# A change to a kernel

A Trainium2 kernel in raw Bass. Each change is traced through the code before it is run; then its result is given, and at the end why.

## The inputs

From the reference program:

~~~python
kernel_name = 'mk_adaln_d2_jaxref_r8_fe24c0'
~~~

The reference program's inputs, by name, type and shape:

~~~text
L0_attn_x: float32 [4, 1024, 128]
L0_attn_W_attn: float32 [128, 384]
L0_attn_b_attn: float32 [384]
L0_attn_W_proj: float32 [128, 128]
L0_attn_b_proj: float32 [128]
L0_ffn_gate_w: float32 [8, 128]
L0_ffn_experts_gate_up: float32 [8, 352, 128]
L0_ffn_experts_down: float32 [8, 128, 176]
L0_ffn_shared_gate_w: float32 [352, 128]
L0_ffn_shared_up_w: float32 [352, 128]
L0_ffn_shared_down_w: float32 [128, 352]
L0_ffn_shared_expert_gate_w: float32 [1, 128]
L0_c: float32 [4, 128]
L0_wmod: float32 [128, 768]
L1_attn_in_W: float32 [128, 128]
L1_attn_in_b: float32 [128]
L1_attn_log_dt: float32 [128]
L1_attn_C: float32 [128, 32, 2]
L1_attn_log_A_real: float32 [128, 32]
L1_attn_A_imag: float32 [128, 32]
L1_attn_D_skip: float32 [128]
L1_attn_glu_W: float32 [256, 128]
L1_attn_glu_b: float32 [256]
L1_attn_out_W: float32 [128, 128]
L1_attn_out_b: float32 [128]
L1_ffn_Wg: float32 [8, 128]
L1_ffn_W1: float32 [8, 352, 128]
L1_ffn_W2: float32 [8, 352, 128]
L1_ffn_W3: float32 [8, 128, 352]
L1_c: float32 [4, 128]
L1_wmod: float32 [128, 768]
~~~

## The kernel

This version passes the check below. Parts that the changes do not touch are left out, as marked.

~~~python
from contextlib import ExitStack
import numpy as np
import concourse.bass as bass
from concourse import mybir
F32 = mybir.dt.float32
BF16 = mybir.dt.bfloat16
U32 = mybir.dt.uint32
ALU = mybir.AluOpType
ACT = mybir.ActivationFunctionType
AX = mybir.AxisListType
P = 128
NB, T, C = 4, 1024, 128
TOK = NB * T
NT = TOK // P
TPB = T // P
ST = 512
NH, HD = 16, 8
# ... lines 18 to 36 left out
def after(eng, sem, n):
    if not (isinstance(n, int) and n <= 0):
        eng.wait_ge(sem, n)
def staged(eng, count, *stages, unroll=2):
    deep = max(delay for delay, f in stages)
# ... lines 42 to 48 left out
class Work:
    pass
# ... lines 51 to 69 left out
def front_phase(nc, w, d, m):
    with ExitStack() as ctx:
        sb = lambda n, s, t=F32: ctx.enter_context(nc.sbuf_tensor(n, s, t))
        ps = lambda n, s, t=F32: ctx.enter_context(nc.psum_tensor(n, s, t))
# ... lines 74 to 90 left out
        pT, pq = ps("pT", [P, ST]), ps("pq", [P, 4, ST])
# ... lines 92 to 108 left out
        with nc.Block() as block:
            @block.sync
            def _(sp):
# ... lines 112 to 115 left out
                def rope_part(u):
                    sp.dma_start(w.rope[:, :, u * ST:(u + 1) * ST], d.rope[:, :, u * ST:(u + 1) * ST]).then_inc(rope_in[u], 16)
# ... lines 118 to 180 left out
            def _(dve):
# ... lines 182 to 184 left out
                def statistics(b):
                    dve.wait_ge(x_in[b], 16)
                    batch_statistics(nc, link, w, b).then_inc(var_done, 1)
                def shifts(b):
                    dve.wait_ge(root_done, b + 1)
                    t = tiles_of(b)
                    link(v.reciprocal(w.rstd[:, t], w.t1[:, t]))
                    v.scalar_tensor_tensor(out=shift[:, t], in0=w.mean[:, t], scalar=-1.0, in1=w.rstd[:, t], op0=ALU.mult,
                                           op1=ALU.mult).then_inc(shifted, 1)
# ... lines 194 to 216 left out
                def turned(s):
# ... lines 218 to 222 left out
                    for n in range(4):
                        dve.wait_ge(qk_ps, 4 * s + n + 1)
                        v.scalar_tensor_tensor(out=raw[u][:, n, :], in0=pq[:, n, :], scalar=w.bqk[:, n:n + 1],
                                               in1=w.rope[:, n // 2, u * ST:(u + 1) * ST], op0=ALU.add, op1=ALU.mult).then_inc(qk_out, 1)
# ... lines 227 to 282 left out
            def _(act):
                def root(b):
                    act.wait_ge(var_done, b + 1)
                    of_batch = w.t1[:, b * TPB:(b + 1) * TPB]
                    nc.scalar.activation(of_batch, of_batch, ACT.Sqrt).then_inc(root_done, 1)
                def norm(s):
                    act.wait_ge(shifted, s // 2 + 1)
                    after(act, tr_done, s - 1)
                    for j in range(4):
                        t = 4 * s + j
                        ins = nc.scalar.activation(xn[s % 2][:, j, :], w.x[:, t, :], ACT.Identity, bias=shift[:, t:t + 1],
                                                   scale=w.rstd[:, t:t + 1])
                    ins.then_inc(norm_done, 1)
                def modulate(s):
# ... lines 297 to 300 left out
                    nc.scalar.activation(hT[s % 2][:], pT[:], ACT.Identity, bias=w.mod[:, 0, s // 2:s // 2 + 1],
                                         scale=w.mod[:, 1, s // 2:s // 2 + 1]).then_inc(h_done, 1)
# ... lines 303 to 359 left out
                def transpose(s):
                    pe.wait_ge(norm_done, s + 1)
                    after(pe, h_done, s)
                    for j in range(4):
                        ins = nc.tensor.transpose(pT[:, j * C:(j + 1) * C], xn[s % 2][:, j, :], w.ident[:])
                    ins.then_inc(tr_done, 1)
# ... lines 366 to 485 left out
def behind(t, m):
# ... lines 487 to 506 left out
def load_quad(sp, w, d, t):
    b, quad, buf = t // NQ, t % NQ, w.qk[t % 4]
    row = 0
    for n, rows in enumerate((3, 2, 1)):
        for side, term, step in ((0, n, 0), (1, 0, C * T)):
            for s in range(2):
# ... lines 513 to 515 left out
                sp.dma_start(buf[lo:lo + rows * HD, side].rearrange("p x t -> p (x t)"), src).then_inc(w.qk_in[t % 4], 16)
        row += rows
def attention_phase(nc, w, d):
    with ExitStack() as ctx:
        sb = lambda n, s, t=F32: ctx.enter_context(nc.sbuf_tensor(n, s, t))
        ps = lambda n, s, t=F32: ctx.enter_context(nc.psum_tensor(n, s, t))
# ... lines 522 to 539 left out
        places = w.powr[:].rearrange("p a g l -> p (a g l)")
# ... lines 541 to 565 left out
        with nc.Block() as block:
# ... lines 567 to 720 left out
            def _(act):
# ... lines 722 to 726 left out
                for t in range(NQUAD):
                    for m, units in enumerate(TITEMS):
# ... lines 729 to 735 left out
                        nc.scalar.activation(prob[:, at:at + len(units), 0:n], slot_of(t, m)[:, :, 0:n], ACT.Exp,
                                             scale=float(HD) ** -0.5).then_inc(exp_done, 1)
# ... lines 738 to 743 left out
            def _(dve):
# ... lines 745 to 797 left out
                for t in range(NQUAD + 1):
                    for m in range(NTI):
                        ring(behind(t, m))
NE = 8
SI = 352
# ... lines 803 to 811 stand in the diff
GU = 2 * P + 112
def chunks_of(width):
    return {176: [128, 48], 352: [128, 128, 96]}[width]
def weights_parts(nc, w, d, layer, ctx, banks_of, freed):
# ... lines 816 to 827 stand in the diff
    ahead = 1 - layer
    place = lambda e: 0 if e == NE else e + ahead
    def load(sp, e):
        if e == NE:
            u, srcs, dn_src = WB, (d.sg, d.su), d.sd
        else:
            u, srcs, dn_src = e % WB, [a[e] for a in ups], down[e]
            if e >= WB:
                sp.wait_ge(w_tr, place(e - WB) + 1)
        if layer == 0 and e < NE:
            sp.wait_ge(zeroed, 1)
            sp.dma_start(rows[u][:, 0:2], srcs[0].rearrange("(k r) c -> r k c", k=2)[0:P]).then_inc(w_in[u], 16)
            sp.dma_start(rows[u][0:48, 2], srcs[0][I + P:2 * I]).then_inc(w_in[u], 16)
            sp.dma_start(rows[u][64:112, 2], srcs[0][P:I]).then_inc(w_in[u], 16)
        else:
            for k, src in enumerate(srcs):
                sp.dma_start(rows[u][:, k], src.rearrange("(n p) c -> p n c", p=R)).then_inc(w_in[u], 16)
        sp.dma_start(dn[u][:, 0:dn_src.shape[1]], dn_src).then_inc(w_in[u], 16)
    def transposes(pe, e):
        u, nk, width = (WB, 2, SI) if e == NE else (e % WB, NK, I)
        pe.wait_ge(w_in[u], 16 * (4 if layer == 0 and e < NE else nk + 1) * (1 if e == NE else e // WB + 1))
        freed(pe, e, w_out)
        up, bank = banks_of(e)
# ... lines 851 to 862 left out
    def copies(act, e):
        nk, width = (2, SI) if e == NE else (NK, I)
        act.wait_ge(w_tr, place(e) + 1)
        if layer == 0 and e < NE:
            act.wait_ge(down_zeroed, 1)
        up, bank = banks_of(e)
# ... lines 869 to 883 left out
def route_parts(nc, w, d, layer, ctx, bank, gate):
# ... lines 885 to 896 left out
    sb = lambda n, s, t=F32: ctx.enter_context(nc.sbuf_tensor(f"{n}_{layer}", s, t))
# ... lines 898 to 902 left out
    ex = sb("ex", [P, NT, 8])
    den = sb("den", [P, NT])
    idx = sb("idx", [P, NT, 8], U32)
    idf = sb("idf", [P, NT, 2])
# ... lines 907 to 914 left out
    shift = sb("shift", [P, NT]) if layer == 1 else None
# ... lines 916 to 918 left out
    ge, jump = sb("ge", [P, MOST, NE]), sb("jump", [P, MOST, NE])
# ... lines 920 to 926 stand in the diff
    lg_ps, lg_out, sub_done, ex_done = sem("lg_ps"), sem("lg_out"), sem("sub_done"), sem("ex_done")
    counted, rank_in, ranked, slots_done = sem("counted"), sem("rank_in"), sem("ranked"), sem("slots_done")
    tails_set, tails_out, done_set = sem("tails_set"), sem("tails_out"), sem("done_set")
    g_ps, s_done, hid_done, d_ps, sh_out = sem("g_ps"), sem("s_done"), sem("hid_done"), sem("d_ps"), sem("sh_out")
# ... lines 931 to 936 stand in the diff
        pg, pd = bank[:, 2:6].rearrange("p (u k) t -> p u k t", k=2), bank[:, 6:8]
# ... lines 938 to 963 left out
    load_weights, transpose_weights, copy_weights, clear_rows, w_read, w_copied = weights_parts(nc, w, d, layer, ctx, banks_of, weights_freed)
# ... lines 965 to 978 left out
    def tail(sp, e):
        if e == 0:
            sp.wait_ge(tails_set, 1)
        at = sp.value_load(w.tail[0:1, e:e + 1], min_val=0, max_val=XROWS - P)
        sp.dma_start(d.xg[layer][bass.ds(at, P), :], w.empty[:, e]).then_inc(tails_out, 16)
    def gpsimd_part(pool):
        if layer == 0:
            clear_rows(pool)
        for k in range(2):
            nc.gpsimd.iota(w.h[k][:, :, C:C + 1].bitcast(U32), pattern=[[2, NT], [0, 1]], base=k,
                           channel_multiplier=2 * NT).then_inc(ids_set, 1)
        pool.wait_ge(ids_set, 2)
    def scatter(pool, n):
        t, k = divmod(n, 2)
        b = t // TPB
        if n % (2 * TPB) == 0:
            pool.wait_ge(h_kept, b + 1)
            pool.wait_ge(slots_done, b + 1)
        nc.gpsimd.indirect_dma_start(out=d.xg[layer], out_offset=bass.IndirectOffsetOnAxis(ap=w.slot[:, k, t:t + 1], axis=0),
                                     in_=w.h[k][:, t, :], in_offset=None).then_inc(scattered[b], 16)
    link = Chain(nc.vector, r_step)
    def tables(dve, wave):
# ... lines 1001 to 1005 left out
        if last:
            link(v.tensor_tensor(off[:], got, first_row[:], ALU.add))
            v.tensor_copy(w.tail[:], off[:]).then_inc(tails_set, 1)
# ... lines 1009 to 1038 left out
        v.tensor_copy(w.tile_expert[:, begin // UN:end // UN], word[:, 0:n // UN]).then_inc(tables_set, 1)
# ... lines 1040 to 1044 left out
        yield
    def vector_part(dve):
        v = nc.vector
        weight = lambda k, b: w.h[k][:, tiles_of(b), C + 1:C + 2].rearrange("p t o -> p (t o)")
        def statistics(b):
            if layer == 1:
                dve.wait_ge(gate.x_done, 2 * b + 2)
            batch_statistics(nc, link, w, b).then_inc(var_done, 1)
        def shifts(b):
            dve.wait_ge(root_done, b + 1)
            t = tiles_of(b)
# ... lines 1056 to 1063 stand in the diff
                v.tensor_tensor(h, h, w.modr[:, 2 * layer, b:b + 1, :].to_broadcast([P, 4, C]), ALU.add).then_inc(h_done, 1)
        def rows(b):
            dve.wait_ge(root_done, b + 1)
            link(v.reciprocal(w.rstd[:, tiles_of(b)], w.t1[:, tiles_of(b)]))
            for u in range(2):
                t0 = b * TPB + 4 * u
                for t in range(t0, t0 + 4):
                    ins = v.tensor_scalar(w.h[0][:, t, 0:C], w.x[:, t, :], w.mean[:, t:t + 1], w.rstd[:, t:t + 1],
                                          ALU.subtract, ALU.mult)
                link(ins)
# ... lines 1074 to 1080 stand in the diff
            dve.wait_ge(lg_out, b + 1)
            for t in range(b * TPB, (b + 1) * TPB):
                ins = v.max(top[:, t, :], lg[:, t, 0:NE])
# ... lines 1084 to 1089 stand in the diff
            link(v.tensor_copy(idf[:, s, :], idx[:, s, 0:2]))
            eb = w.iota[:, 0:NE].rearrange("p (e o) -> p e o", o=1).to_broadcast([P, NE, TPB])
            for k in range(2):
                of_k = idf[:, s, k:k + 1].rearrange("p t o -> p o t").to_broadcast([P, NE, TPB])
                ins = v.tensor_tensor(hot[:, k], eb, of_k, ALU.is_equal)
            link(ins)
            link(v.tensor_tensor(run[b][:, :, 1:TPB + 1], hot[:, 0], hot[:, 1], ALU.add))
            v.tensor_tensor_scan(out=cum[b][:].rearrange("p e t -> p (e t)"), data0=keep_sum[:].rearrange("p e t -> p (e t)"),
                                 data1=run[b][:].rearrange("p e t -> p (e t)"), initial=0.0, op0=ALU.mult,
                                 op1=ALU.add).then_inc(counted, 1)
# ... lines 1100 to 1105 stand in the diff
                dve.wait_ge(ex_done, 2 * b + 2)
                link(v.tensor_scalar(w.shw[:, s], w.shw[:, s], 1.0, None, ALU.add))
                v.reciprocal(w.shw[:, s], w.shw[:, s])
                link(v.tensor_reduce(den[:, s], ex[:, s, :], AX.X, ALU.add))
                link(v.reciprocal(weight(0, b), den[:, s]))
                v.tensor_tensor(weight(1, b), weight(0, b), ex[:, s, 1], ALU.mult)
            else:
                for k in range(2):
                    v.tensor_copy(weight(k, b), top[:, s, k])
            dve.wait_ge(rank_in, b + 1)
            ins = v.tensor_tensor(row[:], rank_ps.rearrange("p (e t) -> p e t", e=NE),
                                  first_row[:].rearrange("p (e o) -> p e o", o=1).to_broadcast([P, NE, TPB]), ALU.add)
            if b in wave_of:
                ins = v.tensor_copy(count[:, wave_of[b]], total_ps)
            ins.then_inc(ranked, 1)
            dve.wait_ge(ranked, b + 1)
            for k in range(2):
                ins = v.tensor_tensor(row_of[:, k], hot[:, k], row[:], ALU.mult)
            link(ins)
            link(v.tensor_reduce(slf[:], row_of[:].rearrange("p k e t -> p k t e"), AX.X, ALU.add))
            v.tensor_copy(w.slot[:, :, s], slf[:]).then_inc(slots_done, 1)
            dve.wait_ge(slots_done, b + 1)
# ... lines 1128 to 1148 left out
        else:
# ... lines 1150 to 1154 left out
            statistics(0)
            gate.gated(dve, 3)
            shifts(0)
            gate.residual(dve, 2)
            normed_rows(0)
            gate.gated(dve, 4)
            gate.residual(dve, 3)
            experts_of(0)
            gate.gated(dve, 5)
            gate.residual(dve, 4)
            places(0)
            statistics(1)
# ... lines 1167 to 1169 left out
            shifts(1)
# ... lines 1171 to 1176 stand in the diff
                    products(s)
            if b in wave_of and b + 1 < NB:
                for step in tables(dve, wave_of[b]):
                    pass
            if b + 1 < NB:
                if b + 2 < NB:
                    statistics(b + 2)
                experts_of(b + 1)
            if layer == 0:
# ... lines 1186 to 1203 stand in the diff
        def transposed(s):
            act.wait_ge(tr_done, s + 1)
            after(act, lg_ps, s - HB + 1)
            nc.scalar.copy(hT[:, s % HB, :], pT).then_inc(hT_done, 1)
        def second_copy(b):
            act.wait_ge(h_done, 2 * b + 2)
            nc.scalar.copy(w.h[1][:, tiles_of(b), 0:C], w.h[0][:, tiles_of(b), 0:C]).then_inc(h_kept, 1)
        def exponentials(b):
# ... lines 1212 to 1214 left out
            act.wait_ge(lg_out, b + 1)
            nc.scalar.activation(w.shw[:, s], lg[:, s, NE], ACT.Exp, scale=-1.0).then_inc(ex_done, 1)
# ... lines 1217 to 1230 left out
        def batch(b):
            transposed(2 * b)
            transposed(2 * b + 1)
            second_copy(b)
            if b + 1 < NB:
                if layer == 1 and b == 0:
                    for s in range(5, 2 * NB):
                        gate.sigmoid(act, s)
                root(b + 1)
                if layer == 1:
                    norm(b + 1)
# ... lines 1242 to 1244 left out
        root(0)
        if layer == 1:
# ... lines 1247 to 1252 stand in the diff
        for b in range(NB):
            for e in WEIGHTS_AT[b][0]:
                if layer == 0:
                    shared(e)
                copy_weights(act, e)
            if b + 1 < NB:
                batch(b + 1)
            for e in WEIGHTS_AT[b][1]:
# ... lines 1261 to 1264 left out
                copy_weights(act, e)
        if layer == 0:
            shared_out(2 * NB - 1)
    def tensor_part(pe):
# ... lines 1269 to 1282 stand in the diff
            ins.then_inc(lg_ps, 1)
        def ranks(b):
            pe.wait_ge(counted, b + 1)
            pe.wait_ge(hT_done, 2 * b + 2)
            nc.tensor.matmul(rank_ps, w.trib[:], run[b][:, :, 1:TPB + 1], start=True, stop=False)
            ins = nc.tensor.matmul(rank_ps, w.onesb[:], cum[b][:, :, 0:TPB], start=False, stop=True)
            if b in wave_of:
                ins = nc.tensor.matmul(total_ps, w.onesb[:], cum[b][:, :, TPB:TPB + 1], start=True, stop=True)
            ins.then_inc(rank_in, 1)
        def up(n):
            m, turn = n % M, turn_of_chunk(n)
            pair_freed(pe, turn, w_copied)
# ... lines 1295 to 1306 left out
        def shared(s):
            if s == 0:
                pe.wait_ge(w_copied, 1)
# ... lines 1310 to 1316 left out
        def batch(b):
            for s in (2 * b, 2 * b + 1):
                transpose(s)
            for s in (2 * b, 2 * b + 1):
                logits(s)
# ... lines 1322 to 1326 left out
        batch(0)
# ... lines 1328 to 1332 left out
        ranks(0)
        if layer == 1:
            gate.gates(pe, 6)
            gate.project(pe, 5)
            gate.gates(pe, 7)
# ... lines 1338 to 1343 stand in the diff
                    shared(e)
                transpose_weights(pe, e)
            if b + 1 < NB:
                batch(b + 1)
            for e in WEIGHTS_AT[b][1]:
                if layer == 0:
                    shared(e)
                if b + 1 < NB:
                    ranks(b + 1)
# ... lines 1353 to 1359 stand in the diff
    return made
def experts_parts(nc, w, d, layer, ctx, bank, routed):
# ... lines 1362 to 1364 left out
    waves = WAVES[layer]
    first_of = {begin: v for v, begin in enumerate([0] + [end for b, end in waves[:-1]])}
    sb = lambda n, s, t=F32: ctx.enter_context(nc.sbuf_tensor(f"{n}_{layer}", s, t))
    sem = lambda n: semaphore_of(nc, ctx, f"{n}_{layer}")
    xt = [sb(f"xt{u}", [P, XW]) for u in range(UN)]
# ... lines 1370 to 1373 left out
    else:
        free = w.y[:].rearrange("p a b c -> p (a b c)")
# ... lines 1376 to 1384 stand in the diff
    pads_set, hid_set, gate_laid, up_laid = sem("pads_set"), sem("hid_set"), sem("gate_laid"), sem("up_laid")
    sh_gated, sh_added = sem("sh_gated"), sem("sh_added")
    in_ps, in_T, up_ps, s_done, hid_done, dn_ps, y_done = (
        sem("ein_ps"), sem("ein_T"), sem("eup_ps"), sem("es_done"), sem("ehid_done"), sem("edn_ps"), sem("ey_done"))
    def expert_reader(eng):
        words, reached = {}, []
        def expert(n):
            if n in first_of and n not in reached:
                reached.append(n)
                eng.wait_ge(routed.tables_set, 2 * first_of[n] + 2)
            if n // UN not in words:
                words[n // UN] = eng.value_load(w.tile_expert[0:1, n // UN:n // UN + 1], min_val=0, max_val=8 ** UN - 1)
            return (words[n // UN] >> (3 * (n % UN))) & (NE - 1)
        return expert
    def sync_part(sp):
        rows = d.xg[layer].rearrange("(i p) c -> i p c", p=P)
        for n in range(NSLOT):
            if n in first_of:
                wave = first_of[n]
                sp.wait_ge(routed.tables_set, 2 * wave + 2)
                if wave == len(waves) - 1:
                    sp.wait_ge(routed.tails_out, 16 * NE)
                for b in range(waves[wave - 1][0] + 1 if wave else 0, waves[wave][0] + 1):
                    sp.wait_ge(w.scattered[layer][b], 16 * 2 * TPB)
# ... lines 1409 to 1425 stand in the diff
            act.wait_ge(in_ps, n + 1)
            after(act, up_ps, n - 3)
            nc.scalar.copy(xT[n % 4][:], pT[n % 2]).then_inc(in_T, 1)
# ... lines 1429 to 1432 left out
        def silu(n):
# ... lines 1434 to 1439 left out
                ins = nc.scalar.activation(sg[n % 2][:].rearrange("p m c -> p (m c)"), pg[n % 2][:, 0:M * P], ACT.Silu)
# ... lines 1441 to 1449 stand in the diff
                if layer == 1:
                    lay_up(n + 2)
            if 0 <= n + 1 < NSLOT:
# ... lines 1453 to 1458 stand in the diff
            after(dve, up_ps, n - WST + 1)
            e = expert(n)
            of_e = w.up[:, bass.ds(e, 1)][:, 0, 0, :]
            nc.vector.tensor_copy(up_at[n % WST][:, 0:of_e.shape[-1]], of_e).then_inc(gate_laid, 1)
# ... lines 1463 to 1470 stand in the diff
            else:
# ... lines 1472 to 1477 left out
        def added(b):
# ... lines 1479 to 1484 stand in the diff
            for u in range(WST):
# ... lines 1486 to 1499 stand in the diff
                    dve.wait_ge(routed.sh_out, 2 * NB)
                (gated, added)[(n // 8 - 1) % 2]((n // 8 - 1) // 2)
    def tensor_part(pe):
# ... lines 1503 to 1509 stand in the diff
            pe.wait_ge(gate_laid, n + 1)
# ... lines 1511 to 1521 left out
            ins.then_inc(up_ps, 1)
# ... lines 1523 to 1535 stand in the diff
            if n + 1 == 0:
                pe.wait_ge(routed.w_copied, NE + 1 - layer)
                if layer == 0:
                    pe.wait_ge(routed.sh_out, 2 * NB)
                else:
                    pe.wait_ge(pads_set, 1)
            if 0 <= n + 1 < NSLOT:
# ... lines 1543 to 1548 stand in the diff
    return made
def outputs_of(d, s):
    rows = d.yk[0:2 * TOK, :].rearrange("(p t k) c -> p (t k c)", t=NT, k=2)
    return rows[:, s * 4 * 2 * C:(s + 1) * 4 * 2 * C]
def combine_parts(nc, w, d, ctx):
    sem = lambda n: semaphore_of(nc, ctx, n)
    gat = [w.h[s // 4][:].rearrange("p t c -> p (t c)")[:, s % 4 * 2 * ST:(s % 4 + 1) * 2 * ST] for s in range(2 * NB)]
# ... lines 1556 to 1577 left out
    made = Work()
    made.sync, made.vector, made.scalar = sync_part, vector_part, scalar_part
    return made
def first_sum(nc, w, d, ctx):
# ... lines 1582 to 1598 left out
    def statistics(dve, b):
        dve.wait_ge(x_done, 2 * b + 2)
        batch_statistics(nc, link, w, b).then_inc(var_done, 1)
    made = Work()
    made.load, made.combine, made.statistics, made.x_done, made.var_done = load, combine, statistics, x_done, var_done
    return made
def layer_phase(nc, w, d, m, layer):
    with ExitStack() as ctx:
        bank = ctx.enter_context(nc.psum_tensor(f"banks_{layer}", [P, 8, ST], F32))
        gate = gate_parts(nc, w, d, m, ctx, bank) if layer == 1 else None
        routed = route_parts(nc, w, d, layer, ctx, bank, gate)
# ... lines 1610 to 1612 left out
        with nc.Block() as block:
            @block.sync
            def _(sp):
                routed.sync(sp)
                experts.sync(sp)
                for u in range(UN):
                    sp.wait_ge(w.y_out[layer][u], 16 * (NSLOT // UN))
# ... lines 1620 to 1626 left out
            def _(pool):
                if layer == 0:
                    experts.clear(pool)
                routed.gpsimd(pool)
                ahead = 2 * NT if layer == 0 else ROWS_AHEAD
                for n in range(ahead):
# ... lines 1633 to 1640 stand in the diff
                experts.vector(dve)
                if layer == 0:
                    w.first.combine(dve, 0)
                    w.first.combine(dve, 1)
                    w.first.statistics(dve, 0)
# ... lines 1646 to 1648 left out
            def _(act):
                routed.scalar(act)
# ... lines 1651 to 1654 left out
            def _(pe):
                routed.tensor(pe)
# ... lines 1657 to 1659 left out
CG = P // NSTATE
# ... lines 1661 to 1670 left out
def s4_parameter_parts(nc, w, d, m, ctx, pm, px, spare, px_read):
    glub, inb, outb, dskip, cols = m.glub, m.inb, m.outb, m.dskip, m.cols
    sb = lambda n, s, t=F32: ctx.enter_context(nc.sbuf_tensor(n, s, t))
# ... lines 1674 to 1679 left out
    half_pi, own = sb("half_pi", [P, 1]), sb("own", [P, 2, CG])
    powr = w.powr
    third = [w.qk[2 + k][:].rearrange("p s x t -> p (s x t)").bitcast(F32) for k in range(2)]
# ... lines 1683 to 1809 left out
    def sines(act, n):
# ... lines 1811 to 1814 left out
        nc.scalar.activation(im, im, ACT.Sin, scale=TWO_PI).then_inc(sin_done, 1)
        nc.scalar.activation(re, re, ACT.Sin, scale=-TWO_PI, bias=half_pi[:]).then_inc(sin_done, 1)
# ... lines 1817 to 1823 left out
    def scalar(act, s, place):
        if (s, place) == (2, 1):
            act.wait_ge(c_step, 1)
            nc.scalar.activation(ex[:, 0, :], cols[:, R_, :], ACT.Exp)
            nc.scalar.activation(ex[:, 1, :], cols[:, R_, :], ACT.Exp, scale=float(P)).then_inc(e_done, 1)
        for n in MAGNITUDES.get((s, place), ()):
            magnitudes(act, n)
        if (s, place) == (5, 0):
            act.wait_ge(c_step, 5)
            nc.scalar.activation(zz[:], tt[:], ACT.Sin, scale=TWO_PI).then_inc(e_done, 1)
# ... lines 1834 to 1843 left out
    def phases(dve):
        v = nc.vector
        v.memset(own[:], 0.0).then_inc(own_clear, 1)
# ... lines 1847 to 1886 left out
    made = Work()
    made.loads, made.coefficient_loads, made.rates, made.gpsimd = loads, coefficient_loads, rates, gpsimd
    made.stored_behind, made.powers_kept, made.kernel_kept = stored_behind, powers_kept, kernel_kept
    made.coefficient_columns, made.weights, made.tensor, made.scalar = coefficient_columns, weights, tensor, scalar
    made.exponentials, made.phases, made.coefficients = exponentials, phases, coefficients
    return made
def s4_core(nc, w, d, m):
# ... lines 1894 to 1896 left out
    with ExitStack() as ctx:
        sb = lambda n, s, t=F32: ctx.enter_context(nc.sbuf_tensor(n, s, t))
# ... lines 1899 to 1906 left out
        bank = ctx.enter_context(nc.psum_tensor("s4_banks", [P, 8, ST], F32))
# ... lines 1908 to 1919 left out
        x_done, var_done, combine, statistics = w.first.x_done, w.first.var_done, w.first.combine, w.first.statistics
        shifted, norm_done, turn_ps, turn_out = sem("shifted4"), sem("norm4"), sem("turn_ps"), sem("turn_out")
        tz_in = [sem(f"tz_in{n}") for n in range(NI)]
        t_ps, y_ps, y_out = sem("t_ps"), sem("y_ps"), sem("y_out4")
        y_st = [sem(f"y_st{u}") for u in range(2)]
        with nc.Block() as block:
            @block.sync
            def _(sp):
# ... lines 1928 to 1943 left out
                for n in range(NI):
                    sp.wait_ge(y_out, n + 1)
# ... lines 1946 to 1950 left out
            def _(dve):
                v = nc.vector
                link = Chain(dve, i_step)
                def shifts(b):
                    dve.wait_ge(root_done, b + 1)
                    t = slice(b * TPB, (b + 1) * TPB)
                    link(v.reciprocal(w.rstd[:, t], w.t1[:, t]))
                    v.scalar_tensor_tensor(out=shift[:, t], in0=w.mean[:, t], scalar=-1.0, in1=w.rstd[:, t], op0=ALU.mult,
                                           op1=ALU.mult).then_inc(shifted, 1)
# ... lines 1960 to 2035 left out
            def _(act):
                def root(b):
                    of_batch = w.t1[:, b * TPB:(b + 1) * TPB]
                    act.wait_ge(var_done, b + 1)
                    nc.scalar.activation(of_batch, of_batch, ACT.Sqrt).then_inc(root_done, 1)
                def norm(b):
                    act.wait_ge(shifted, b + 1)
                    act.wait_ge(x_done, b + 5)
                    for t in range(b * TPB, (b + 1) * TPB):
                        ins = nc.scalar.activation(h[:, t, :], w.x[:, t, :], ACT.Identity, bias=shift[:, t:t + 1],
                                                   scale=w.rstd[:, t:t + 1])
                    ins.then_inc(norm_done, 1)
                def transposed(s):
                    act.wait_ge(tr_done, s + 1)
                    after(act, u_ps, s - 1)
                    nc.scalar.activation(hT[s % 2], bank[:, s % 2, :], ACT.Identity, bias=w.mod1[:, 0, s // 2:s // 2 + 1],
                                         scale=w.mod1[:, 1, s // 2:s // 2 + 1]).then_inc(hT_done, 1)
                def turned(n):
                    for a in range(2):
                        act.wait_ge(turn_ps, 2 * n + a + 1)
                        nc.scalar.copy(vr[:, n, a].rearrange("p g l -> p (g l)"), bank[:, 4 + (2 * n + a) % 4, :]).then_inc(turn_out, 1)
                def gelu(n):
                    act.wait_ge(y_ps, n + 1)
                    after(act, y_st[n % 2], 16 * (n // 2))
                    nc.scalar.activation(yl[n % 2], bank[:, (4 + n) % 8, :].rearrange("p (g l) -> p g l", g=GI), ACT.Gelu).then_inc(y_out, 1)
# ... lines 2061 to 2075 left out
                def transpose(s):
                    pe.wait_ge(norm_done, s // 2 + 1)
                    after(pe, hT_done, s - 1)
                    for j in range(4):
                        ins = nc.tensor.matmul(bank[:, s % 2, j * C:(j + 1) * C], h[:, 4 * s + j, :], w.flip[:], start=True, stop=True)
                    ins.then_inc(tr_done, 1)
# ... lines 2082 to 2142 left out
def gate_parts(nc, w, d, m, ctx, bank):
    gluT, glub = m.gluT, m.glub
    sb = lambda n, s, t=F32: ctx.enter_context(nc.sbuf_tensor(n, s, t))
# ... lines 2146 to 2154 left out
    def load(sp, s):
        sp.dma_start(yT[s], d.yt[:, s * ST:(s + 1) * ST]).then_inc(y_in[s], 16)
# ... lines 2157 to 2185 left out
    made = Work()
    made.load, made.gates, made.project, made.sigmoid, made.gated, made.residual = load, gates, project, sigmoid, gated, residual
    made.x_done = x_done
    return made
def program(nc, d):
    d.qk = nc.dram_tensor("qk", [2, NB, 3, C, T], BF16, kind="Internal").ap()
    d.xg = [nc.dram_tensor(f"xg{layer}", [XROWS, XW], F32, kind="Internal").ap() for layer in range(2)]
    d.yk = nc.dram_tensor("yk", [2 * TOK + 2 * NE * P, C], F32, kind="Internal").ap()
# ... lines 2194 to 2198 left out
    with ExitStack() as ctx:
        sb = lambda n, shape, t=F32: ctx.enter_context(nc.sbuf_tensor(n, shape, t))
# ... lines 2201 to 2215 left out
        w.y_out = [[ctx.enter_context(nc.semaphore(f"tile_out{u}_{layer}")) for u in range(UN)] for layer in range(2)]
# ... lines 2217 to 2224 left out
        w.qk = [operands.enter_context(nc.sbuf_tensor(f"qk{b}", [P, 2, 2, T], BF16)) for b in range(4)]
# ... lines 2226 to 2231 left out
        w.powr = operands.enter_context(nc.sbuf_tensor("powr", [P, 2, NG, LW], F32))
# ... lines 2233 to 2245 left out
        w.tile_row, w.tail = sb("tile_row", [P, NSLOT], mybir.dt.int32), sb("tail", [P, NE], mybir.dt.int32)
        sums = ExitStack()
        w.first = first_sum(nc, w, d, sums)
        for layer in range(2):
# ... lines 2250 to 2304 left out
~~~

## The check

Each version is built for the chip and then run in the instruction-level simulator with its race detector on. The run must end, and the outputs must be finite and agree with the reference within bounds. A version can fail by a data race, a semaphore race, a deadlock, NaN or inf, wrong values, a read of memory that it has not written, or a refusal by the build. The simulator fills memory that was never written with NaN and refuses most reads of bytes that still belong to an earlier tile.

## Change 1, to the kernel above

~~~diff
--- before.py
+++ after.py
@@ -803,9 +803,11 @@
 XW = C + 2
 NSLOT = 2 * NT + NE
 UN = 8
-WAVES = [[(2, 40), (NB - 1, NSLOT)], [(1, 24), (2, 40), (NB - 1, NSLOT)]]
-TAILS_AT = 24
-ROWS_AHEAD = 40
+WAVES = [[(2, 40), (NB - 1, NSLOT)], [(0, 8), (1, 24), (2, 40), (NB - 1, NSLOT)]]
+TAILS_AT = (24, 32)
+LAST_TABLE_AT = (4, 24)
+DEEP = (UN, 3 * UN)
+ROWS_AHEAD = 32
 RTILES = NT + 1
 EMPTY = NE * RTILES
 XROWS = (EMPTY + NE) * P
@@ -816,12 +818,18 @@
     I = (176, 352)[layer]
     NK = layer + 1
     R = 88
-    WB = 4
+    WB = 4 + 2 * layer
     sb = lambda n, s, t=F32: ctx.enter_context(nc.sbuf_tensor(f"{n}_w{layer}", s, t))
     sem = lambda n: semaphore_of(nc, ctx, f"{n}_w{layer}")
-    rows = [sb(f"rows{u}", [P, 3, C] if layer == 0 and u < WB else [R, 2, 4, C]) for u in range(WB + 1 - layer)]
+    own = WB + 1 if layer == 0 else 4
+    rows = [sb(f"rows{u}", [P, 3, C] if layer == 0 and u < WB else [R, 2, 4, C]) for u in range(own)]
     zeroed, down_zeroed = sem("w_zeroed"), sem("down_zeroed")
-    dn = [sb(f"dn{u}", [P, 352]) for u in range(WB + 1 - layer)]
+    dn = [sb(f"dn{u}", [P, 352]) for u in range(own)]
+    if layer == 1:
+        free = w.y[:].rearrange("p a b c -> p (a b c)")
+        for u in range(2):
+            rows.append(free[0:R, u * 8 * C:(u + 1) * 8 * C].rearrange("p (k n c) -> p k n c", k=2, n=4))
+            dn.append(free[:, 2 * 8 * C + u * 352:2 * 8 * C + (u + 1) * 352])
     w_in = [sem(f"w_in{u}") for u in range(WB + 1 - layer)]
     w_tr, w_out = sem("w_tr"), sem("w_out")
     ups, down = ((d.gu0,), d.dn0) if layer == 0 else ((d.w1, d.w2), d.w3)
@@ -920,7 +928,7 @@
     te, tr, word = sb("te", [P, MOST]), sb("tr", [P, MOST]), sb("word", [P, MOST // UN])
     pT, pl = bank[:, 0], bank[:, 1]
     logits_ps, router_ps = pl[:, 0:TPB * NR], pl[:, 0:NR]
-    rank_ps, total_ps = pT[:, 0:TPB * NE], pT[:, TPB * NE:TPB * NE + NE]
+    rank_ps, total_ps = pl[:, P:P + TPB * NE], pl[:, P + TPB * NE:P + TPB * NE + NE]
     r_in, r_tr, r_step = sem("r_in"), sem("r_tr"), sem("r_step")
     var_done, root_done, h_done, tr_done, hT_done, h_kept = (sem("var_done"), sem("root_done"), sem("h_done"),
                                                             sem("tr_done"), sem("hT_done"), sem("h_kept"))
@@ -931,6 +939,7 @@
     ids_set, rt_done, tables_set = sem("ids_set"), sem("rt_done"), sem("tables_set")
     shifted, norm_done = sem("shifted"), sem("norm_done")
     scattered = w.scattered[layer]
+    made = Work()
     if layer == 0:
         sg = [sb(f"sg{u}", [P, ST]) for u in range(2)]
         hid = [sb(f"hid{u}", [P, ST]) for u in range(2)]
@@ -1056,8 +1065,8 @@
             link(v.reciprocal(w.rstd[:, t], w.t1[:, t]))
             v.scalar_tensor_tensor(out=shift[:, t], in0=w.mean[:, t], scalar=-1.0, in1=w.rstd[:, t], op0=ALU.mult,
                                    op1=ALU.mult).then_inc(shifted, 1)
-        def normed_rows(b):
-            for u in range(2):
+        def normed_rows(b, halves=(0, 1)):
+            for u in halves:
                 dve.wait_ge(norm_done, 2 * b + u + 1)
                 h = w.h[0][:, b * TPB + 4 * u:b * TPB + 4 * u + 4, 0:C]
                 link(v.tensor_tensor(h, h, w.modr[:, 2 * layer + 1, b:b + 1, :].to_broadcast([P, 4, C]), ALU.mult))
@@ -1074,7 +1083,7 @@
                 h = w.h[0][:, t0:t0 + 4, 0:C]
                 link(v.tensor_tensor(h, h, w.modr[:, 2 * layer + 1, b:b + 1, :].to_broadcast([P, 4, C]), ALU.mult))
                 v.tensor_tensor(h, h, w.modr[:, 2 * layer, b:b + 1, :].to_broadcast([P, 4, C]), ALU.add).then_inc(h_done, 1)
-        def experts_of(b):
+        def choice(b):
             s = tiles_of(b)
             dve.wait_ge(lg_ps, 2 * b + 2)
             v.tensor_copy(lg[:, s, :], logits_ps.rearrange("p (t r) -> p t r", r=NR)).then_inc(lg_out, 1)
@@ -1084,6 +1093,7 @@
             link(ins)
             if layer == 0:
                 v.tensor_tensor(ex[:, s, :], top[:, s, :], top[:, s, 0:1].to_broadcast([P, TPB, 8]), ALU.subtract).then_inc(sub_done, 1)
+            yield
             for t in range(b * TPB, (b + 1) * TPB):
                 ins = v.max_index(idx[:, t, :], top[:, t, :], lg[:, t, 0:NE])
             link(ins)
@@ -1100,6 +1110,10 @@
             if b + 1 < NB:
                 dve.wait_ge(counted, b + 1)
                 link(v.tensor_copy(run[b + 1][:, :, 0:1], cum[b][:, :, TPB:TPB + 1]))
+            yield
+        def experts_of(b):
+            for step in choice(b):
+                pass
         def places(b):
             s = tiles_of(b)
             if layer == 0:
@@ -1171,6 +1185,43 @@
             gate.residual(dve, 6)
             gate.residual(dve, 7)
             normed_rows(1)
+            for step in tables(dve, 0):
+                pass
+            statistics(2)
+            experts_of(1)
+            shifts(2)
+            places(1)
+            second = tables(dve, 1)
+            third = tables(dve, 2)
+            def beside(n):
+                if n == -2:
+                    normed_rows(2)
+                if n in (-1, 0):
+                    next(second)
+                    next(second)
+                if n == 1:
+                    statistics(3)
+                    made.choice2 = choice(2)
+                if n == 3:
+                    next(made.choice2)
+                if n == 4:
+                    next(made.choice2)
+                    shifts(3)
+                if n == 6:
+                    places(2)
+                if n in (7, 8):
+                    normed_rows(3, (n - 7,))
+                if n in (9, 10):
+                    next(third)
+                    next(third)
+                if n == 11:
+                    made.choice3 = choice(3)
+                if n in (12, 13):
+                    next(made.choice3)
+                if n == 15:
+                    places(3)
+            made.beside_vector = beside
+            return
         for b in range(NB):
             if layer == 0:
                 for s in WEIGHTS_AT[b][0]:
@@ -1186,18 +1237,16 @@
                 for s in WEIGHTS_AT[b][1]:
                     products(s)
             if b + 1 < NB:
-                if layer == 1 and b + 2 < NB:
-                    shifts(b + 2)
                 places(b + 1)
                 if b + 2 < NB:
-                    (rows, normed_rows)[layer](b + 2)
+                    rows(b + 2)
     def scalar_part(act):
         def root(b):
             act.wait_ge(var_done, b + 1)
             nc.scalar.activation(w.t1[:, tiles_of(b)], w.t1[:, tiles_of(b)], ACT.Sqrt).then_inc(root_done, 1)
-        def norm(b):
+        def norm(b, halves=(0, 1)):
             act.wait_ge(shifted, b + 1)
-            for t in range(b * TPB, (b + 1) * TPB):
+            for t in range(b * TPB + 4 * halves[0], b * TPB + 4 * halves[-1] + 4):
                 ins = nc.scalar.activation(w.h[0][:, t, 0:C], w.x[:, t, :], ACT.Identity, bias=shift[:, t:t + 1], scale=w.rstd[:, t:t + 1])
                 if t % 4 == 3:
                     ins.then_inc(norm_done, 1)
@@ -1247,6 +1296,33 @@
             norm(0)
             gate.sigmoid(act, 4)
         batch(0)
+        if layer == 1:
+            for e in range(3):
+                copy_weights(act, e)
+            transposed(2)
+            transposed(3)
+            second_copy(1)
+            for e in range(3, 6):
+                copy_weights(act, e)
+            root(2)
+            norm(2)
+            for e in range(6, NE):
+                copy_weights(act, e)
+            def beside(n):
+                if n == -1:
+                    second_copy(2)
+                if n in (0, 1):
+                    transposed(4 + n)
+                if n == 2:
+                    root(3)
+                if n in (5, 6):
+                    norm(3, (n - 5,))
+                if n in (9, 10):
+                    transposed(n - 3)
+                if n == 11:
+                    second_copy(3)
+            made.beside_scalar = beside
+            return
         if layer == 0:
             copy_weights(act, NE)
             exponentials(0)
@@ -1269,14 +1345,13 @@
         def transpose(s):
             pe.wait_ge(h_done, s + 1)
             after(pe, hT_done, s)
-            after(pe, ranked, s // 2)
             for j in range(4):
                 ins = nc.tensor.transpose(pT[:, j * C:(j + 1) * C], w.h[0][:, 4 * s + j, 0:C], w.ident[:])
             ins.then_inc(tr_done, 1)
         def logits(s):
             b, u = s // 2, s % 2
             pe.wait_ge(hT_done, s + 1)
-            after(pe, lg_out, b)
+            after(pe, ranked, b)
             for j in range(4):
                 at = (4 * u + j) * NR
                 ins = nc.tensor.matmul(logits_ps[:, at:at + NR], hT[:, s % HB, j * C:(j + 1) * C], w.rt[:], start=True, stop=True)
@@ -1338,6 +1413,31 @@
             gate.project(pe, 6)
             gate.project(pe, 7)
             pe.wait_ge(gate.x_done, 2 * NB)
+            for e in range(3):
+                transpose_weights(pe, e)
+            batch(1)
+            for e in range(3, 6):
+                transpose_weights(pe, e)
+            ranks(1)
+            for e in range(6, NE):
+                transpose_weights(pe, e)
+            def beside(n):
+                if n in (0, 1):
+                    transpose(4 + n)
+                if n == 2:
+                    logits(4)
+                    logits(5)
+                if n == 5:
+                    ranks(2)
+                if n in (9, 10):
+                    transpose(n - 3)
+                if n == 11:
+                    logits(6)
+                    logits(7)
+                if n == 14:
+                    ranks(3)
+            made.beside_tensor = beside
+            return
         for b in range(NB):
             for e in WEIGHTS_AT[b][0]:
                 if layer == 0:
@@ -1353,7 +1453,6 @@
                 transpose_weights(pe, e)
         if layer == 0:
             down(NU - 1)
-    made = Work()
     made.sync, made.gpsimd, made.vector, made.scalar, made.tensor = sync_part, gpsimd_part, vector_part, scalar_part, tensor_part
     made.scatter, made.tables, made.tail, made.tails_out = scatter, tables, tail, tails_out
     made.tables_set, made.ranked, made.w_read, made.w_copied, made.sh_out = tables_set, ranked, w_read, w_copied, sh_out
@@ -1376,9 +1475,13 @@
         up_at = [free[:, u * 2 * M * P:(u + 1) * 2 * M * P] for u in range(WST)]
         hid = [free[:, (2 * WST + u) * M * P:(2 * WST + u + 1) * M * P].rearrange("p (m c) -> p m c", m=M) for u in range(WST)]
     sg = [sb(f"esg{u}", [P, M, P]) for u in range(2)]
-    yo = [sb(f"yo{u}", [P, C]) for u in range(UN)]
-    place = sb("place", [P, UN], U32)
-    pT, pd = [bank[:, 0, 0:P], bank[:, 6, 0:P]], [bank[:, 1, 0:C], bank[:, 7, 0:C]]
+    deep = DEEP[layer]
+    yo = [sb(f"yo{u}", [P, C])[:] for u in range(UN)]
+    if layer == 1:
+        behind = w.v[:].rearrange("p a b c -> p (a b c)")[:, 2 * ST:2 * ST + (deep - UN) * C]
+        yo += [behind[:, u * C:(u + 1) * C] for u in range(deep - UN)]
+    place = sb("place", [P, deep], U32)
+    pT, pd = [bank[:, k, 0:P] for k in ((0, 6), (6, 6))[layer]], [bank[:, k, 0:C] for k in ((1, 7), (7, 7))[layer]]
     pg, pu = [bank[:, 2], bank[:, 4]], [bank[:, 3], bank[:, 5]]
     x_in = [sem(f"xin{u}") for u in range(UN)]
     y_out = w.y_out[layer]
@@ -1409,17 +1512,19 @@
             after(sp, y_done, n - UN + 1)
             at = sp.value_load(w.tile_row[0:1, n:n + 1], min_val=0, max_val=EMPTY + NE - 1)
             sp.dma_start(xt[n % UN][:], rows[bass.ds(at, 1)][0]).then_inc(x_in[n % UN], 16)
-            if TAILS_AT <= n < TAILS_AT + NE:
-                routed.tail(sp, n - TAILS_AT)
+            if TAILS_AT[layer] <= n < TAILS_AT[layer] + NE:
+                routed.tail(sp, n - TAILS_AT[layer])
     def clear(pool):
         for u in range(WST):
             ins = pool.memset(hid[u][:, 1, :], 0.0)
         ins.then_inc(hid_set, 1)
     def scatter(pool, n):
-        u = n % UN
+        u = n % deep
         pool.wait_ge(y_done, n + 1)
+        if deep > UN:
+            after(pool, y_out[n % UN], 16 * (n // UN))
         nc.gpsimd.indirect_dma_start(out=d.yk, out_offset=bass.IndirectOffsetOnAxis(ap=place[:, u:u + 1], axis=0),
-                                     in_=yo[u][:], in_offset=None).then_inc(y_out[u], 16)
+                                     in_=yo[u], in_offset=None).then_inc(y_out[n % UN], 16)
     def scalar_part(act):
         expert = expert_reader(act)
         def x_copy(n):
@@ -1441,9 +1546,12 @@
             ins.then_inc(s_done, 1)
         def y_copy(n):
             act.wait_ge(dn_ps, n + 1)
-            after(act, y_out[n % UN], 16 * (n // UN))
-            nc.scalar.activation(yo[n % UN][:], pd[n % 2], ACT.Copy, scale=xt[n % UN][:, C + 1:C + 2]).then_inc(y_done, 1)
-        act.wait_ge(routed.ranked, NB)
+            after(act, y_out[n % UN], 16 * ((n - deep) // UN + 1))
+            nc.scalar.activation(yo[n % deep], pd[n % 2], ACT.Copy, scale=xt[n % UN][:, C + 1:C + 2]).then_inc(y_done, 1)
+        if layer == 0:
+            act.wait_ge(routed.ranked, NB)
+        else:
+            act.wait_ge(routed.w_copied, NE)
         for n in range(-2, NSLOT + 1):
             if 0 <= n + 2 < NSLOT:
                 x_copy(n + 2)
@@ -1453,6 +1561,8 @@
                 silu(n + 1)
             if 0 <= n - 1 < NSLOT:
                 y_copy(n - 1)
+            if layer == 1:
+                routed.beside_scalar(n)
     def vector_part(dve):
         expert = expert_reader(dve)
         def lay_gate(n):
@@ -1463,8 +1573,8 @@
         def product(n):
             dve.wait_ge(s_done, n + 1)
             after(dve, dn_ps, n - WST + 1)
-            after(dve, y_out[n % UN], 16 * (n // UN))
-            nc.vector.tensor_copy(place[:, n % UN:n % UN + 1], xt[n % UN][:, C:C + 1].bitcast(U32))
+            after(dve, y_out[n % UN], 16 * ((n - deep) // UN + 1))
+            nc.vector.tensor_copy(place[:, n % deep:n % deep + 1], xt[n % UN][:, C:C + 1].bitcast(U32))
             if layer == 0:
                 nc.vector.tensor_tensor(hid[n % WST][:, 0, :], sg[n % 2][:, 0, :], pg[n % 2][:, P:2 * P], ALU.mult)
                 ins = nc.vector.tensor_tensor(hid[n % WST][0:48, 1, :], sg[n % 2][0:48, 1, :], pg[n % 2][0:48, 2 * P:3 * P], ALU.mult)
@@ -1479,6 +1589,7 @@
             dve.wait_ge(sh_gated, b + 1)
             of_batch = slice(b * TPB, (b + 1) * TPB)
             nc.vector.tensor_tensor(w.x[:, of_batch, :], w.x[:, of_batch, :], w.sh[:, of_batch, :], ALU.add).then_inc(sh_added, 1)
+        dve.wait_ge(routed.w_copied, NE + 1 - layer)
         if layer == 0:
             dve.wait_ge(hid_set, 1)
         else:
@@ -1486,14 +1597,15 @@
                 for k in range(2):
                     ins = nc.vector.memset(up_at[u][:, k * M * P + 352:(k + 1) * M * P], 0.0)
             ins.then_inc(pads_set, 1)
-        dve.wait_ge(routed.w_copied, NE + 1 - layer)
         table = routed.tables(dve, len(waves) - 1)
         for n in range(-2, NSLOT):
             if 0 <= n + 2 < NSLOT:
                 lay_gate(n + 2)
             if 0 <= n + 1 < NSLOT:
                 product(n + 1)
-            if 4 <= n < 8:
+            if layer == 1:
+                routed.beside_vector(n)
+            if LAST_TABLE_AT[layer] <= n < LAST_TABLE_AT[layer] + 4:
                 next(table)
             if layer == 0 and 8 <= n and n % 8 == 0:
                 if n == 8:
@@ -1503,7 +1615,7 @@
         expert = expert_reader(pe)
         def t_in(n):
             pe.wait_ge(x_in[n % UN], 16 * (n // UN + 1))
-            after(pe, in_T, n - 1)
+            after(pe, in_T, n - 1 + layer)
             nc.tensor.transpose(pT[n % 2], xt[n % UN][:, 0:C], w.ident[:]).then_inc(in_ps, 1)
         def up(n):
             pe.wait_ge(in_T, n + 1)
@@ -1523,13 +1635,16 @@
         def down(n):
             e = expert(n)
             pe.wait_ge(hid_done, n + 1)
-            after(pe, y_done, n - 1)
+            after(pe, y_done, n - 1 + layer)
             wt = w.down[:, bass.ds(e, 1)][:, 0]
             for m, cw in enumerate(cols):
                 cw = P if layer == 0 else cw
                 ins = nc.tensor.matmul(pd[n % 2], hid[n % WST][0:cw, m, :], wt[0:cw, m, :], start=m == 0, stop=m == M - 1)
             ins.then_inc(dn_ps, 1)
-        pe.wait_ge(routed.ranked, NB)
+        if layer == 0:
+            pe.wait_ge(routed.ranked, NB)
+        else:
+            pe.wait_ge(routed.w_copied, NE)
         for n in range(-2, NSLOT + 1):
             if 0 <= n + 2 < NSLOT:
                 t_in(n + 2)
@@ -1543,6 +1658,8 @@
                 up(n + 1)
             if 0 <= n - 1 < NSLOT:
                 down(n - 1)
+            if layer == 1:
+                routed.beside_tensor(n)
     made = Work()
     made.sync, made.scatter, made.vector, made.scalar, made.tensor = sync_part, scatter, vector_part, scalar_part, tensor_part
     made.clear, made.sh_added = clear, sh_added
@@ -1633,8 +1750,9 @@
                     routed.scatter(pool, n)
                 for n in range(NSLOT):
                     experts.scatter(pool, n)
-                    if ahead + n < 2 * NT:
-                        routed.scatter(pool, ahead + n)
+                    for r in (ahead + 2 * n, ahead + 2 * n + 1):
+                        if r < 2 * NT:
+                            routed.scatter(pool, r)
             @block.vector
             def _(dve):
                 routed.vector(dve)
~~~

### Trace

1. The hunks in order.
- Constants: layer 1 gains wave (0, 8). `TAILS_AT`, `LAST_TABLE_AT` and `DEEP` become per layer, and `ROWS_AHEAD` is 32.
- Weights: `WB` is 6 in layer 1, and sets 4 and 5 of `rows`/`dn` lie in `w.y`.
- `rank_ps`, `total_ps` move from bank 0 to bank 1, columns 128..199.
- `made` is created earlier. `normed_rows` and `norm` take halves. `experts_of` becomes generator `choice`.
- Layer 1's vector, scalar and tensor parts stop early and hand over `beside(n)`. Waits in `transpose` and `logits` change.
- Experts: `yo` and `place` have 24 slots in layer 1 (16 of `yo` in `w.v`). `pT` is bank 6 twice and `pd` bank 7 twice. The `in_T`, `y_done`, `y_out` and start waits change, and DVE's `w_copied` wait moves up.
- Pool: two row scatters follow each output scatter.

2. Do the new wave ends promise only full tiles? Batch 0 gives 2048 rows, or 16 tiles' worth. Eight partly filled tiles cost at most 7 whole ones, leaving 9 >= 8. Batch 1 gives 32-7=25 >= 24, and batch 2 gives 48-7=41 >= 40. The ends are multiples of `UN`, so no packed word straddles a wave.

3. Weights, layer 1. `w_in` has 6 semaphores, and a set takes two `ups` loads plus `dn`. The wait is `16 * (nk + 1) * (e // WB + 1)`, or 48 for e=0..5 and 96 for e=6,7. Loads 6 and 7 wait `w_tr` >= 1 and 2. Own buffers: previously WB+1-layer = 4, now `own` = 4, so no growth. In `w.y`, rows end at 2048 and `dn` at 2752 floats. Could `up_at` zeroing or laying destroy sets 4 and 5? `dve.wait_ge(routed.w_copied, NE + 1 - layer)` now precedes the memset and asks for 8; ACT and PE also start on `w_copied` NE. Closed. Whether `gate_parts` keeps anything in `w.y` is in left-out lines.

4. Bank 1. `logits_ps` ends by 72 columns if NR is 9, below 128. Can `logits(2b+2)` write while DVE reads `rank_ps` of b? `after(pe, ranked, b)` waits for the previous batch's `ranked`, incremented after both reads. Can `ranks(b)` write while DVE copies logits? It waits `counted` b+1, later on DVE than that copy. The `start=True` of ranks clears bits only after logits are finished and copied. Bank 0 then has only transposes and ACT's copy: `after(pe, hT_done, s)` and `tr_done` alternate them. The removed `ranked` wait in `transpose` protected the old rank place only.

5. Layer 0. `(n - 8) // 8 + 1` equals n//8, so its `y_out` waits are unchanged. `in_T` and `y_done` add layer = 0. With 64 ahead scatters no r is below 64. The `ranked` wait moved from transpose to the later logits, so no new cycle arises.

6. Layer 1 prologue. PE: weights 0..2, `batch(1)`, weights 3..5, `ranks(1)`, 6..7. ACT: copies 0..2, transposed 2 and 3, `second_copy(1)`, copies 3..5, `root(2)`, `norm(2)`, copies 6..7. DVE: tables 0, `statistics(2)`, `experts_of(1)`, `shifts(2)`, `places(1)`. `experts_of(1)` needs `lg_ps` 4, after ACT's transposed. `shifts(2)` needs `root(2)`, after copies 3..5, which need PE past `batch(1)`. `ranks(1)` needs `counted` 2, before `shifts`. No cycle.

7. Batch 2 beside slots. DVE -2 does `normed_rows(2)`; ACT -1 second copy; PE 0 and 1 transpose 4 and 5; ACT 0 and 1 copy them. PE 2 does logits; DVE 3 takes `lg_ps` 6; DVE 4 the scan; PE 5 ranks; DVE 6 places. Each waits on the same or an earlier trip. `down(4)` on PE 5 needs `product(4)` of DVE 3, fine.

8. Batch 3. DVE 1 statistics(3), ACT 2 root, DVE 4 shifts, ACT 5 and 6 norm halves, DVE 7 and 8 rows, PE 9 and 10 transposes, ACT 9 and 10 copies, PE 11 logits, DVE 12 and 13 choice, PE 14 ranks, DVE 15 places. `norm(3,(0,))` covers t=24..27 and (1,) 28..31, each with one `norm_done`. Logits(6) need `ranked` 3, given at DVE 6. The hT wait for s=7 is `lg_ps` 8-HB; HB is not shown, but `lg_ps` is already 6, enough for HB >= 2.

9. Pool against depth. 32 row scatters (batches 0 and 1) need `places(1)` and `second_copy(1)`. After output 0, row 32 waits for `slots_done` 3 at DVE 6. Rows 32..47 go by output 7. Row 48, after output 8, waits for DVE 15, which needs products to 16. `y_copy` for n < 24 waits on nothing of `y_out`: (23-24)//8+1 = 0. So pool's stall cannot block DVE. Slot 24 needs `scattered[2]` 256 and `tables_set` 6 (DVE 10). Slot 40 needs `tables_set` 8: table 3 runs at DVE 24..27, after `places(3)`. SP's tail at 32 waits `tails_set` with slot 32 already loaded. Closed.

10. Could two scatters on one `y_out` meet a wait early? The Trainium skill's DMA page warns that two DMAs in flight on one semaphore let a wait pass early. Here n and n+8 share one, yet `after(pool, y_out[n % UN], 16 * (n // UN))` permits only one in flight. `y_copy(24)` waits 16, i.e. scatter 0, the last user of slot 0. n=71 waits 16*6, up to scatter 47. `place` has the same wait. SP's ending asks 16*9.

11. Single banks 6 and 7. `t_in(n)` waits `in_T` >= n, the previous copy done. `down(n)` waits `y_done` >= n. ACT copies n+1 on the trip before PE's t_in(n+2), so no loop. Routing keeps banks 0 and 1, and the gate/up results 2..5.

12. Scratch and generators. `yo` in `w.v` begins at 1024 and ends at 3072; `statistics(3)` now runs beside it, and its scratch is in left-out lines. A scratch of 8*128=1024 floats would fit exactly below. `hot`, `row` are written by choice(3) at 13, after `places(2)` at 6. `tables` is advanced four times, as `next(table)` was. `choice` yields twice and gets two nexts. `beside` reads `made`, now bound earlier, and the routed parts run before the experts' parts.

13. No printed line yields a fault. The riskiest accesses are the output scatters from a deeper ring, closed by the pool's `after(pool, y_out...)`, and weight sets 4 and 5 in `w.y`, closed against the experts by the moved `w_copied` wait. Unseen uses of `w.y` and `w.v` leave some risk; the forecast is a pass.

Verdict before the run: it passes the check (chance of passing: 74 in 100).

### Result

The version passed the check. It also gave the right result on a Trainium2 chip.

## Why change 1 passed

A near version deadlocked:

~~~text
DeadlockException: Deadlock detected!
simulate(): machine quiescent with 26 timeline(s) still parked — deadlock:
  core 0 I-17241: parked on SemWait { wait: SyncWait { sync_type: semaphore, id: 249, ant_name: Some("ey_done_1"), wait_mode: sem_ge_imm, wait_value: Some(1), wait_reg: None }, receive_overhead_ns: 0 }
  core 0 I-18440: parked on SemWait { wait: SyncWait { sync_type: semaphore, id: 249, ant_name: Some("ey_done_1"), wait_mode: sem_ge_imm, wait_value: Some(1), wait_reg: None }, receive_overhead_ns: 8 }
[cut]
~~~

From that version to this one:

~~~diff
--- before.py
+++ after.py
@@ -1312,16 +1312,14 @@
                 if n == -1:
                     second_copy(2)
-                if n == 1:
-                    transposed(4)
-                    transposed(5)
+                if n in (0, 1):
+                    transposed(4 + n)
                 if n == 2:
                     root(3)
                 if n in (5, 6):
                     norm(3, (n - 5,))
-                if n == 9:
+                if n in (9, 10):
+                    transposed(n - 3)
+                if n == 11:
                     second_copy(3)
-                if n == 10:
-                    transposed(6)
-                    transposed(7)
             made.beside_scalar = beside
             return
@@ -1425,7 +1423,6 @@
                 transpose_weights(pe, e)
             def beside(n):
-                if n == 0:
-                    transpose(4)
-                    transpose(5)
+                if n in (0, 1):
+                    transpose(4 + n)
                 if n == 2:
                     logits(4)
@@ -1433,7 +1430,6 @@
                 if n == 5:
                     ranks(2)
-                if n == 9:
-                    transpose(6)
-                    transpose(7)
+                if n in (9, 10):
+                    transpose(n - 3)
                 if n == 11:
                     logits(6)
~~~

In layer 1 the routing work of batches 2 and 3 now shares in-order queues with the expert slots. The easiest thing to break is `transpose(s)`: all transposes write the one bank `pT`, and `after(pe, hT_done, s)` makes each wait until ACT has copied the previous one.

In the near version PE ran `transpose(4)` and `transpose(5)` at n = 0, while ACT ran `transposed(4)` only at n = 1. `transpose(5)` needs `hT_done` at 5. Before supplying it, ACT must do `x_copy(3)`, which waits `in_ps` at 4. That comes from PE's `t_in(3)` at n = 1, behind the stuck transpose. `y_copy(0)` follows `x_copy(3)`, so the first `y_done` never arrives. The message fits, since it shows waits on `ey_done_1` at 1. Those are likely downstream waiters, and the cut text does not name the PE and ACT pair. Transposes 6 and 7 had the same form at n = 9 against 10.

Here `if n in (0, 1):` stands on both sides. `transposed(4)` runs on ACT at n = 0, needing only PE's work up to n = 0, and `transpose(5)` comes at PE's n = 1. `if n in (9, 10):` does the same for 6 and 7. The rule comes from the code's waits and queue order.

The trace in hindsight. The forecast was right. Steps 7 and 8 decided it by placing the transposes and copies on trips 0, 1 and 9, 10; step 4 had named the `hT_done` alternation. Step 7's "Each waits on the same or an earlier trip" holds when recounted: `transpose(5)` at PE trip 1 needs `hT_done` 5 from ACT trip 0. It did not spell out this pair, the one that the near version broke.

One detail of step 12 is false: `choice(3)` writes `hot` at 13 but not `row`, which only `places` writes, so `row` is next written by `places(3)` at 15. Both writes still follow `places(2)`, whose reads of `hot` and `row` DVE has waited for through `link`, so the forecast does not change. The numbers in steps 9 and 10 also recount: row 48 follows output 8, and slot 71 waits 16*6, up to scatter 47.

Steps 3 and 12 left other users of `w.y` and `w.v` open because those lines are left out; step 12's scratch size was a guess. The simulator pass and the right chip result found no fault there.

To carry over. When two fills of a single PSUM buffer, the second waiting for the copy of the first, are spread over the trips of another pipeline on in-order queues, check that the copy freeing the buffer runs on its engine before any instruction that needs what the producer has queued behind the second fill; two fills in one trip with the first copy a trip later, behind such an instruction, deadlock.
